# A change to a kernel

A Trainium2 kernel in raw Bass. Each change is traced through the code before it is run; then its result is given, and at the end why.

## The inputs

From the reference program:

~~~python
kernel_name = 'mk_sandwich_d1_jaxref_r4_fd27de'
_drawn_inputs = setup_inputs
def setup_inputs(seed: int=0):
    np.random.seed(seed)
    _w = jnp.asarray
    def _L0_attn_setup():
        import jax, jax.numpy as jnp
        import numpy as np
        key = jax.random.key(seed)
        k1, k2, k3 = jax.random.split(key, 3)
        B, L, D = (8, 1024, 256)
        s = 1.0 / np.sqrt(D)
        return {'x': jax.random.normal(k1, (B, L, D), dtype=jnp.float32), 'Wg': jax.random.normal(k2, (D, D), dtype=jnp.float32) * s, 'bg': jnp.zeros((D,), dtype=jnp.float32), 'Wo': jax.random.normal(k3, (D, D), dtype=jnp.float32) * s, 'bo': jnp.zeros((D,), dtype=jnp.float32)}
    _L0_attn_in = _L0_attn_setup()
    def _L0_ffn_setup():
        import jax, jax.numpy as jnp
        import numpy as np
        E = 8
        C = 320
        D = 256
        H = 1024
        B, S = (4, 512)
        key = jax.random.key(seed)
        ks = jax.random.split(key, 12)
        sc = 0.02
        return {'input': jax.random.normal(ks[0], (B, S, D), jnp.float32), 'router_w': jax.random.normal(ks[1], (D, E), jnp.float32) * sc, 'router_b': jnp.zeros((E,), jnp.float32), 'w1': jax.random.normal(ks[2], (E, D, H), jnp.float32) * sc, 'b1': jnp.zeros((E, H), jnp.float32), 'w2': jax.random.normal(ks[3], (E, H, D), jnp.float32) * sc, 'b2': jnp.zeros((E, D), jnp.float32), 'ow1': jax.random.normal(ks[4], (D, H), jnp.float32) * sc, 'ob1': jnp.zeros((H,), jnp.float32), 'ow2': jax.random.normal(ks[5], (H, D), jnp.float32) * sc, 'ob2': jnp.zeros((D,), jnp.float32)}
    _L0_ffn_in = _L0_ffn_setup()
    _d = {'L0_attn_x': _L0_attn_in['x'], 'L0_attn_Wg': _L0_attn_in['Wg'], 'L0_attn_bg': _L0_attn_in['bg'], 'L0_attn_Wo': _L0_attn_in['Wo'], 'L0_attn_bo': _L0_attn_in['bo'], 'L0_ffn_router_w': _L0_ffn_in['router_w'], 'L0_ffn_router_b': _L0_ffn_in['router_b'], 'L0_ffn_w1': _L0_ffn_in['w1'], 'L0_ffn_b1': _L0_ffn_in['b1'], 'L0_ffn_w2': _L0_ffn_in['w2'], 'L0_ffn_b2': _L0_ffn_in['b2'], 'L0_ffn_ow1': _L0_ffn_in['ow1'], 'L0_ffn_ob1': _L0_ffn_in['ob1'], 'L0_ffn_ow2': _L0_ffn_in['ow2'], 'L0_ffn_ob2': _L0_ffn_in['ob2']}
    _x0 = _d['L0_attn_x']
    _d['L0_attn_x'] = jax.random.normal(jax.random.fold_in(jax.random.key(seed), 1), (16, 1024, 256), dtype=_x0.dtype)
    del _x0
    return _d
def setup_inputs(seed=0):
    import zlib
    import numpy as np
    out = dict(_drawn_inputs(seed))
    spreads = {'L0_attn_bg': (0.0, 0.1),
     'L0_attn_bo': (0.0, 0.1),
     'L0_ffn_router_b': (0.0, 0.1),
     'L0_ffn_b1': (0.0, 0.1),
     'L0_ffn_b2': (0.0, 0.1),
     'L0_ffn_ob1': (0.0, 0.1),
     'L0_ffn_ob2': (0.0, 0.1)}
    factors = {}
    for name, (base, spread) in spreads.items():
        noise = np.random.default_rng([zlib.crc32(name.encode()), seed]).standard_normal(out[name].shape)
        drawn = base * np.exp(spread * noise) if base else spread * noise
        out[name] = jnp.asarray(drawn.astype(out[name].dtype))
    for name, factor in factors.items():
        out[name] = (out[name] * factor).astype(out[name].dtype)
    return out
~~~

## The kernel

This version passes the check below. Parts that the changes do not touch are left out, as marked.

~~~python
from contextlib import ExitStack
import concourse.bass as bass
from concourse import mybir
ALU = mybir.AluOpType
ACT = mybir.ActivationFunctionType
F32 = mybir.dt.float32
F32R = mybir.dt.float32r
BF16 = mybir.dt.bfloat16
I32 = mybir.dt.int32
AX_X = mybir.AxisListType.X
P = 128
D = 256
DC = D // P
H = 1024
HC = H // P
E = 8
C = 320
TG = 4
GT = TG * P
ROW = D + 3
PITCH = 260
# ... lines 22 to 27 stand in the diff
def grp(i, u, k):
    return i + (u + k) // 2, (u + k) % 2
def cnt(g, n, k):
    return g[0] * (2 * n) + (g[1] * n + k)
def landed(g, n=1):
# ... lines 33 to 38 stand in the diff
    B, L, _ = x.shape
    N = B * L
    NG = N // GT
    assert L == 2 * GT and Wg.shape == (D, D) and w1.shape == (E, D, H)
    out_rows = out.rearrange("b l d -> (b l) d")
    with ExitStack() as ctx:
        def sb(name, shape, dt=F32):
            return ctx.enter_context(nc.sbuf_tensor(name, shape, dt))
        def sem(name):
            return ctx.enter_context(nc.semaphore(name))
        def sems(name):
            return [sem(f"{name}{v}") for v in range(2)]
        xbuf = nc.dram_tensor("xbuf", [E * C, ROW], F32).ap()
        st = [sb(f"st{k}", [P, TG, 6]) for k in range(4)]
        stage = sb("stage", [P, 2, 2048])
        WgT = [sb(f"WgT_{p}", [P, DC, D], F32R) for p in ("hi", "lo")]
        WoT = [sb(f"WoT_{p}", [P, DC, D], F32R) for p in ("hi", "lo")]
        W1 = [[sb(f"W1_{p}{v}", [P, DC, H], F32R) for p in ("hi", "lo")] for v in range(2)]
        W2 = [[sb(f"W2_{p}{v}", [P, HC, D], F32R) for p in ("hi", "lo")] for v in range(2)]
        bias_rows = sb("bias_rows", [P, P])
        biasT = sb("biasT", [P, P])
        bo_b = sb("bo_b", [P, D])
        ob2_b = sb("ob2_b", [P, D])
        b2_b = sb("b2_b", [P, E, D])
# ... lines 63 to 67 left out
        xin = [sb(f"xin{v}", [P, TG, D]) for v in range(2)]
        xe = [xin[v][:].rearrange("p t d -> p (t d)")[:, 0:ET * PITCH].rearrange("p (t d) -> p t d", d=PITCH)
              for v in range(2)]
        tok = sb("tok", [P, TG, D])
# ... lines 72 to 77 left out
        hst_lo = sb("hst_lo", [P, DC, GT], F32R)
        att = sb("att", [P, TG, D])
        tok2 = sb("tok2", [P, TG, D])
        xfT_hi = sb("xfT_hi", [P, DC, GT], F32R)
        xfT_lo = sb("xfT_lo", [P, DC, GT], F32R)
        hid = [sb(f"hid{v}", [P, GT]) for v in range(2)]
        hid_hi = [sb(f"hid_hi{r}", [P, GT], F32R) for r in range(4)]
        hid_lo = [sb(f"hid_lo{r}", [P, GT], F32R) for r in range(4)]
        late = [W1[0][p][:].rearrange("p c h -> p (c h)") for p in range(2)]
        def hid_of(j, p, tail=False):
# ... lines 88 to 94 stand in the diff
            return buf[:].rearrange("p t d -> p (t d)").rearrange("p (c n) -> p c n", c=DC)
        W_raw = [outt[n][:, DC:2 * DC, :] for n in range(2)]
        xn_raw = [by_feature(ysb), by_feature(tok2)]
        xf_raw = by_feature(ysb)
        x1 = [sb(f"x1_{v}", [P, TG, PITCH]) for v in range(2)]
        rw = sb("rw", [P, DC, 2 * E], F32R)
        rw_raw = sb("rw_raw", [P, DC, 2 * E])
        neg_bg = sb("neg_bg", [P, DC])
        rb_b = sb("rb_b", [P, E])
        first = sb("first", [P, E])
# ... lines 105 to 112 left out
        rstd = {k: sb(f"rstd{k}", [P, TG]) for k in (0, 1, 3)}
        nmr = {k: sb(f"nmr{k}", [P, TG]) for k in (0, 1, 3)}
# ... lines 115 to 126 left out
        psT = ctx.enter_context(nc.psum_tensor("psT", [P, DC, GT], F32))
# ... lines 128 to 130 left out
        psA_t = psA[:].rearrange("p a (t d) -> p (a t) d", d=D)
        psY_t = psY[:].rearrange("p a (t d) -> p (a t) d", d=D)
        last_sum = (psY_t[:, 0, :], psA_t[:, 0, :], psY_t[:, 2, :])
        logitsT = psT[0:2 * E, 0, :]
        logits = psT[:, 1, 0:P].rearrange("p (t e) -> p t e", t=TG)
        ranks = psA[:, 1, 0:TG * E].rearrange("p (t e) -> p t e", t=TG)
        s_x_in = sems("s_x_in")
# ... lines 138 to 155 left out
        s_rw_hi = sem("s_rw_hi")
        s_rw_lo = sem("s_rw_lo")
        s_ow_hi = sem("s_ow_hi")
        s_ow_lo = sem("s_ow_lo")
        s_biasT = sem("s_biasT")
        s_st = [sem(f"s_st{k}") for k in range(4)]
        s_ag = [sem(f"s_ag{k}") for k in range(4)]
        s_ve = [sem(f"s_ve{k}") for k in range(4)]
        s_rs = [sem(f"s_rs{k}") for k in range(4)]
        s_nm = [sem(f"s_nm{k}") for k in range(4)]
# ... lines 166 to 171 stand in the diff
        s_keep = sem("s_keep")
        s_ngx = sem("s_ngx")
        s_scan = sem("s_scan")
        s_h_hi = sem("s_h_hi")
        s_h_lo = sem("s_h_lo")
        s_wo = sem("s_wo")
        s_att = sem("s_att")
        s_u = sem("s_u")
        s_x1 = sem("s_x1")
        s_tok2 = sem("s_tok2")
# ... lines 182 to 194 left out
        s_scat = sems("s_scat")
# ... lines 196 to 203 left out
        s_st_out = sems("s_st_out")
        s_we = [sems(f"s_we{m}_") for m in (1, 2)]
        s_we_hi = sem("s_we_hi")
        s_we_lo = sem("s_we_lo")
        s_xe = sems("s_xe")
        s_oidx = sem("s_oidx")
        s_pre = sem("s_pre")
        s_fin = sems("s_fin")
# ... lines 212 to 215 left out
        def stage_w1():
            return stage[:, 0, :].rearrange("p (c h) -> p c h", c=DC)
        def stage_w2():
            return stage[:, 1, :].rearrange("p (c d) -> p c d", c=HC)
        @block.sync
        def _(sp):
            def load(g):
                i, v = g
                sp.dma_start(xin[v][:], x[i, v * GT:(v + 1) * GT, :].rearrange("(t p) d -> p t d", p=P))\
                    .then_inc(s_x_in[v], 16)
# ... lines 226 to 237 left out
            for dst, src in ((bo_b[:], bo), (ob2_b[:], ob2), (rb_b[:], router_b)):
                sp.dma_start(dst, src.partition_broadcast(P)).then_inc(s_w["bcast"], 16)
# ... lines 240 to 247 left out
            def load_w1(e):
                i, v = e
                sp.dma_start(stage_w1(), w1[i * 2 + v].rearrange("(c p) h -> p c h", p=P)).then_inc(s_we[0][v], 16)
            def load_w2(e):
                i, v = e
                sp.dma_start(stage_w2(), w2[i * 2 + v].rearrange("(c p) d -> p c d", p=P)).then_inc(s_we[1][v], 16)
            def store(g):
                i, v = g
                t0 = sure(g)
                sp.wait_ge(s_out, cnt(g, 1, 1))
# ... lines 258 to 295 stand in the diff
                rows = xbuf.rearrange("(e c) w -> e c w", c=C)[ei]
                full = (C // P) * P
                sp.dma_start(xe[v][:, 0:C // P, 0:ROW], rows[0:full].rearrange("(t p) c -> p t c", p=P))\
                    .then_inc(s_xe[v], 16)
                sp.dma_start(xe[v][0:C - full, C // P, 0:ROW], rows[full:C]).then_inc(s_xe[v], 16)
            sp.wait_ge(s_we_hi, 4)
            sp.wait_ge(s_we_lo, 4)
            load_w1((0, 1))
            for v in range(2):
                sp.wait_ge(s_scat[v], landed((NG // 2 - 1, 0), TG))
# ... lines 306 to 309 left out
            load_w2((0, 1))
            def estep(i, u):
# ... lines 312 to 316 left out
                load_w1(far)
# ... lines 318 to 321 left out
                load_w2(far)
            for u in range(2):
                estep(0, u)
            with sp.Fori(1, E // 2 - 1) as i:
# ... lines 326 to 328 left out
        def _(pool):
# ... lines 330 to 339 left out
            pool.memset(zrow[:, D:D + 1], NOWHERE)
            pool.iota(first[:], pattern=[[-1, E]], base=E, channel_multiplier=0, allow_small_or_imprecise_dtypes=True)
            pool.iota(row0[:], pattern=[[C, E]], base=-1, channel_multiplier=0, allow_small_or_imprecise_dtypes=True)
            pool.iota(id_int[:], pattern=[[GT, 2], [P, TG]], base=0, channel_multiplier=1).then_inc(s_const, 1)
            pool.wait_ge(s_const, 1)
            for v in range(2):
                pool.tensor_copy(x1[v][:, :, D:D + 1], id_int[:, v, :].unsqueeze(2)).then_inc(s_id, 1)
            def deviation(k, g, n, extra=0, t0=0):
                pool.wait_ge(s_ve[k], cnt(g, 1, 1) + extra)
                pool.tensor_tensor(rstd[k][:, t0:n], veps[k][:, t0:n], mhalf[:, t0:n], ALU.pow).then_inc(s_rs[k], 1)
                pool.wait_ge(s_rs[k], cnt(g, 1, 1) + extra)
                pool.tensor_tensor(nmr[k][:, t0:n], nmean[k][:, t0:n], rstd[k][:, t0:n], ALU.mult).then_inc(s_nm[k], 1)
            def norm0(g):
# ... lines 353 to 362 stand in the diff
                i, v = g
                pool.wait_ge(s_nm[2], cnt(g, 1, 1))
                pool.wait_ge(s_idx, cnt(g, 1, 1))
                pool.sem_inc(s_held, 1)
                for t in tiles:
                    pool.indirect_dma_start(out=xbuf, out_offset=bass.IndirectOffsetOnAxis(idx[v][:, t:t + 1], 0),
                                            in_=x1[v][:, t, 0:ROW], in_offset=None, bounds_check=E * C - 1,
                                            oob_is_err=False).then_inc(s_scat[v], 16)
            def renumber(g):
                i, v = g
                if live(grp(i, v, -2), NG):
                    pool.wait_ge(s_scat[v], landed(grp(i, v, -2), TG))
                    pool.sem_inc(s_held, 1)
                    pool.tensor_scalar(x1[v][:, :, D:D + 1], x1[v][:, :, D:D + 1], float(2 * GT), None, ALU.add)\
                        .then_inc(s_id, 1)
            def deviation2(g):
                i, v = g
                pool.wait_ge(s_ve[2], cnt(g, 1, 1))
                pool.tensor_tensor(x1[v][:, :, D + 1:D + 2], veps[2][:].unsqueeze(2), mhalf[:].unsqueeze(2), ALU.pow)\
                    .then_inc(s_rs[2], 1)
                pool.wait_ge(s_rs[2], cnt(g, 1, 1))
                pool.tensor_tensor(x1[v][:, :, D + 2:D + 3], nmean[2][:].unsqueeze(2), x1[v][:, :, D + 1:D + 2], ALU.mult)\
                    .then_inc(s_nm[2], 1)
            def norm2(g):
# ... lines 387 to 392 left out
                pool.sem_inc(s_held, 1)
                for t in range(TG):
                    last = pool.tensor_scalar(tok2[:, t, :], x1[v][:, t, 0:D], x1[v][:, t, D + 1:D + 2],
                                              x1[v][:, t, D + 2:D + 3], ALU.mult, ALU.add)
                last.then_inc(s_tok2, 1)
            def state_lo(g):
                i, v = g
                pool.wait_ge(s_wo, cnt(g, 2, 0))
                for c in range(DC):
                    pool.wait_ge(s_h_hi, cnt(g, 2, c + 1))
                    pool.tensor_tensor(hst_lo[:, c, :], hst[v][:, c, :], hst_hi[:, c, :].bitcast(F32), ALU.subtract)\
# ... lines 404 to 415 stand in the diff
                    dispatch(now, range(TG))
                if live(far, NG):
                    state_lo(far)
            def overflow_lo(m, q, beside, n):
                W = (W1, W2)[m]
                for half in range(2):
                    cols = slice(q * 1024 + half * 512, q * 1024 + (half + 1) * 512)
                    hi = W[1][0][:].rearrange("p a b -> p (a b)")[:, cols]
                    dst = W[1][1][:].rearrange("p a b -> p (a b)")[:, cols]
                    pool.wait_ge(s_ow_hi, 2 * m + q + 1)
                    pool.wait_ge(beside, n)
                    pool.tensor_tensor(dst, stage[:, m, cols], hi.bitcast(F32), ALU.subtract).then_inc(s_ow_lo, 1)
            def first_step(now, nxt, far):
                overflow_lo(1, 0, s_att, cnt(nxt, 2, 1))
                deviation(1, nxt, TG)
                norm0(far)
# ... lines 432 to 435 left out
            def second_step(prev, now, nxt, far):
                norm0(far)
                deviation(3, prev, TG, t0=sure(prev))
                deviation(1, nxt, TG)
                renumber(nxt)
                norm2(nxt)
                dispatch(now, range(TG))
                state_lo(far)
            deviation(0, (0, 0), TG)
            deviation(0, (0, 1), TG)
            overflow_lo(0, 0, s_scan, 2)
            deviation(1, (0, 0), TG)
            overflow_lo(0, 1, s_x1, 1)
            deviation2((0, 0))
# ... lines 450 to 460 stand in the diff
                    pool.wait_ge(s_out, cnt(grp(i, v, -2), 1, 1) + NG)
                    pool.wait_ge(s_oidx, cnt(grp(i, v, -2), 1, 1))
                else:
                    pool.wait_ge(s_scat[v], landed((NG // 2 - 1, v), TG))
                    pool.wait_ge(s_out, cnt((NG // 2 - 1, v), 1, 1))
                pool.wait_ge(s_tok2, cnt(e, 1, 1) + NG)
                pool.sem_inc(s_held, 1)
                pool.tensor_copy(x1[v][:, 0:ET, 0:D + 1], xe[v][:, 0:ET, 0:D + 1]).then_inc(s_pre, 1)
            def rows_of(e):
                i, v = e
                pool.wait_ge(s_pre, cnt(e, 1, 1))
                if live(grp(i, v, -2), E):
                    pool.wait_ge(s_fin[v], landed(grp(i, v, -2), ET))
                pool.sem_inc(s_held, 1)
                pool.tensor_copy(oidx[v][:].unsqueeze(2), x1[v][:, 0:ET, D:D + 1]).then_inc(s_oidx, 1)
# ... lines 476 to 480 left out
            def store_rows(e):
# ... lines 482 to 484 left out
                pool.sem_inc(s_held, 1)
                for t in range(ET):
                    store_tile(v, t)
            def last_deviation(t):
                e, c = (E // 2 - 1, 1), slice(t, t + 1)
                pool.wait_ge(s_ve[3], cnt(e, 1, 1) + NG + t)
                pool.tensor_tensor(rstd[3][:, c], veps[3][:, c], mhalf[:, c], ALU.pow).then_inc(s_rs[3], 1)
            def last_store(t):
                pool.wait_ge(s_oidx, cnt((E // 2 - 1, 1), 1, 1))
                pool.wait_ge(s_tail_out, t + 1)
                pool.sem_inc(s_held, 1)
# ... lines 496 to 510 left out
            for v in range(2):
                pool.wait_ge(s_st_out[v], landed((NG // 2 - 1, 0)))
            estep(0, 1)
            with pool.Fori(1, E // 2 - 1) as i:
# ... lines 515 to 525 left out
            for v in range(2):
                pool.wait_ge(s_fin[v], landed((E // 2 - 1, 0), ET))
        @block.scalar
        def _(act):
            act.wait_ge(s_warm, 1)
            act.activation(warm[:], warm[:], ACT.Sigmoid)
            act.sem_inc(s_xn_hi, 2 * DC)
            act.sem_inc(s_h_hi, 2 * DC)
            act.sem_inc(s_xf_hi, DC)
            act.sem_inc(s_hid_hi, HC)
# ... lines 536 to 548 left out
            def norm1(g):
                act.wait_ge(s_nm[1], cnt(g, 1, 1))
                act.wait_ge(s_att, cnt(g, 2, 2))
                for t in range(TG):
                    last = act.activation(att[:, t, :], att[:, t, :], ACT.Identity, bias=nmr[1][:, t:t + 1],
                                          scale=rstd[1][:, t:t + 1])
                last.then_inc(s_u, 1)
            def norm3(g, n, base=0, t0=0):
                act.wait_ge(s_nm[3], cnt(g, 1, 1) + base)
                act.wait_ge(s_y, cnt(g, 2, 2) + 2 * base)
                for t in range(t0, n):
                    last = act.activation(ysb[:, t, :], ysb[:, t, :], ACT.Identity, bias=nmr[3][:, t:t + 1],
                                          scale=rstd[3][:, t:t + 1])
                last.then_inc(s_z, 1)
            def xn_hi(g):
                act.wait_ge(s_gate, cnt(g, 2, 0))
                for c in range(DC):
                    act.wait_ge(s_T0, cnt(g, 2, c + 1))
                    act.activation(xnT_hi[:, c, :], psT[:, c, :], ACT.Copy).then_inc(s_xn_hi, 1)
# ... lines 568 to 579 left out
            def xf_hi(g, n, base=0, turned=psT):
# ... lines 581 to 593 left out
            def weights_hi(e, j):
                i, v = e
                m, q = j // 4, j % 4
                if q == 0:
                    act.wait_ge(s_we[m][v], landed(e))
                dst = (W1, W2)[m][v][0][:].rearrange("p a b -> p (a b)")
                act.activation(dst[:, q * 512:(q + 1) * 512], stage[:, m, q * 512:(q + 1) * 512], ACT.Copy)\
                    .then_inc(s_we_hi, 1)
            def step(i, u):
                now, nxt, far = grp(i, u, 0), grp(i, u, 1), grp(i, u, 2)
                run, up, ahead = live(now, NG), live(nxt, NG), live(far, NG)
                def hidden(js):
                    if run:
                        for j in js:
                            relu(now, j, GT, biasT[:, OB1 + j:OB1 + j + 1], at=sure(now) * P)
                if not up:
                    logits_out(now)
                hidden(range(0, 1))
                if up and run:
                    logits_out(now)
                hidden(range(1, 2))
                norm3(grp(i, u, -1), TG, t0=sure(grp(i, u, -1)))
                hidden(range(2, 4))
                if ahead:
                    xn_hi(far)
                if up:
                    norm1(nxt)
                hidden(range(4, 5))
                if not ahead:
                    for j in range(4 * u, 4 * u + 4):
                        weights_hi((0, 0), j)
                hidden(range(5, 6))
                if ahead:
                    sigmoid(far)
                hidden(range(6, 8))
                if up:
                    xf_hi(nxt, GT)
                if ahead:
                    state_hi(far)
# ... lines 633 to 669 left out
            def overflow_hi(m, q):
                dst = (W1, W2)[m][1][0][:].rearrange("p a b -> p (a b)")
                act.wait_ge(s_w[("ow1", "ow2")[m]], 16)
                act.activation(dst[:, q * 1024:(q + 1) * 1024], stage[:, m, q * 1024:(q + 1) * 1024], ACT.Copy)\
                    .then_inc(s_ow_hi, 1)
            def xn_copy(g, cs):
                for c in cs:
                    act.wait_ge(s_T0, cnt(g, 2, c + 1))
                    act.activation(xn_raw[g[1]][:, c, :], psT[:, c, :], ACT.Copy).then_inc(s_xn_raw, 1)
# ... lines 679 to 682 left out
            def first_norm0(g):
                act.wait_ge(s_nm[0], cnt(g, 1, 1))
                act.wait_ge(s_T0, cnt(g, 2, 0))
                for t in range(TG):
                    last = act.activation(tok[:, t, :], xin[g[1]][:, t, :], ACT.Identity, bias=nmr[0][:, t:t + 1],
                                          scale=rstd[0][:, t:t + 1])
                last.then_inc(s_tok, 1)
# ... lines 690 to 709 left out
            with act.Fori(1, NG // 2 - 1) as i:
                for u in range(2):
                    step(i, u)
            for u in range(2):
                step(NG // 2 - 1, u)
# ... lines 715 to 736 left out
            with act.Fori(1, E // 2 - 1) as i:
# ... lines 738 to 742 left out
        def _(dve):
# ... lines 744 to 748 left out
            dve.sem_inc(s_xn_lo, 2 * DC)
            dve.sem_inc(s_xf_lo, DC)
            dve.sem_inc(s_hid_lo, HC)
            def read_rows(k, src, n, t0=0):
                for t in range(t0, n):
                    last = dve.bn_stats(st[k][:, t, :], src(t))
                last.then_inc(s_st[k], 1)
            def moments(k, g, n, base=0, t0=0):
                dve.wait_ge(s_st[k], cnt(g, 1, 1) + base)
                dve.sem_inc(s_held_v, 1)
                for t in range(t0, n):
                    last = dve.bn_aggr(mv[k][:, t, :], st[k][:, t, :])
                last.then_inc(s_ag[k], 1)
                dve.wait_ge(s_nm[k], cnt(g, 1, 0) + base)
                dve.wait_ge(s_ag[k], cnt(g, 1, 1) + base)
                dve.tensor_scalar(veps[k][:, t0:n].unsqueeze(2), mv[k][:, t0:n, 1:2], EPS, None, ALU.add)
                dve.tensor_scalar(nmean[k][:, t0:n].unsqueeze(2), mv[k][:, t0:n, 0:1], -1.0, None, ALU.mult)\
                    .then_inc(s_ve[k], 1)
            def stats(k, src, g, n, base=0):
                read_rows(k, src, n)
# ... lines 769 to 776 stand in the diff
            def xn_lo(g):
                dve.wait_ge(s_gate, cnt(g, 2, 0))
                for c in range(DC):
                    dve.wait_ge(s_xn_hi, cnt(g, 2, c + 1))
                    dve.tensor_tensor(xnT_lo[:, c, :], psT[:, c, :], xnT_hi[:, c, :].bitcast(F32), ALU.subtract)\
# ... lines 782 to 790 stand in the diff
                    dve.wait_ge(s_h_lo, cnt(grp(i, v, -2), 2, 2))
                for c in cs:
                    gated(g, c)
                    scanned(g, c)
            def gated(g, c):
                dve.wait_ge(s_keep, cnt(g, 2, c + 1))
                dve.scalar_tensor_tensor(out=ngx[:, c, :], in0=keep[:, c, :], scalar=-1.0, in1=psT[:, c, :],
                                         op0=ALU.add, op1=ALU.mult).then_inc(s_ngx, 1)
            def scanned(g, c):
                i, v = g
# ... lines 801 to 806 left out
            def attended(g):
                for a in range(2):
                    dve.wait_ge(s_wo, cnt(g, 2, a + 1))
                    dve.tensor_tensor(att[:, 2 * a:2 * a + 2, :], psA_t[:, 2 * a:2 * a + 2, :],
                                      bo_b[:].unsqueeze(1).to_broadcast([P, 2, D]), ALU.add).then_inc(s_att, 1)
            def stats1(g):
                dve.wait_ge(s_att, cnt(g, 2, 2))
                stats(1, lambda t: att[:, t, :], g, TG)
            def residual1(g):
                i, v = g
# ... lines 817 to 822 stand in the diff
                i, v = g
                dve.wait_ge(s_z, cnt(g, 1, 1))
                if live(grp(i, v, -2), NG):
                    dve.wait_ge(s_st_out[v], landed(grp(i, v, -2)))
                t0 = sure(g)
                dve.tensor_tensor(outt[v][:, t0:TG, :], ysb[:, t0:TG, :], x1[v][:, t0:TG, 0:D], ALU.add)\
                    .then_inc(s_out, 1)
            def read_rows2a(g):
                dve.wait_ge(s_x1, cnt(g, 1, 1))
                read_rows(2, lambda t: x1[g[1]][:, t, 0:D], TG)
            def stats2(g):
                read_rows2a(g)
                moments(2, g, TG)
            def xf_lo(g, n, base=0, turned=psT):
# ... lines 837 to 864 left out
            def place(g):
# ... lines 866 to 880 left out
                if live(grp(i, v, -2), NG):
                    dve.wait_ge(s_scat[v], landed(grp(i, v, -2), TG))
# ... lines 883 to 887 left out
            def result(g, bias, n, base=0, t0=0):
# ... lines 889 to 891 left out
                if t0:
                    dve.tensor_tensor(ysb[:, t0:n, :], psY_t[:, t0:n, :], bias.to_broadcast([P, n - t0, D]), ALU.add)\
                        .then_inc(s_y, 2)
                    return
                for a in range(2):
                    k = min(n - 2 * a, 2)
                    dve.tensor_tensor(ysb[:, 2 * a:2 * a + k, :], psY_t[:, 2 * a:2 * a + k, :],
                                      bias.to_broadcast([P, k, D]), ALU.add).then_inc(s_y, 1)
            def read_rows3(g, n, base=0, t0=0):
                dve.wait_ge(s_y, cnt(g, 2, 2) + 2 * base)
                read_rows(3, lambda t: ysb[:, t, :], n, t0)
            def stats3(g, n, base=0, t0=0):
                read_rows3(g, n, base, t0)
                moments(3, g, n, base, t0)
            def weights_lo(e, j):
# ... lines 907 to 909 left out
                dst = (W1, W2)[m][v][1][:].rearrange("p a b -> p (a b)")[:, q * 512:(q + 1) * 512]
                dve.wait_ge(s_we_hi, cnt(e, 8, j + 1))
                dve.tensor_tensor(dst, stage[:, m, q * 512:(q + 1) * 512], hi.bitcast(F32), ALU.subtract)\
                    .then_inc(s_we_lo, 1)
            def norm2(g, src, n, base=0):
                i, v = g
                if base:
                    dve.wait_ge(s_xe[v], landed(g, 2))
# ... lines 918 to 920 left out
                for t in range(n):
                    last = dve.tensor_scalar(tok2[:, t, :], src[v][:, t, 0:D], src[v][:, t, D + 1:D + 2],
                                             src[v][:, t, D + 2:D + 3], ALU.mult, ALU.add)
                last.then_inc(s_tok2, 1)
            def residual3(e):
# ... lines 926 to 928 left out
                if live(grp(i, v, -2), E):
                    dve.wait_ge(s_fin[v], landed(grp(i, v, -2), ET))
                dve.sem_inc(s_held_v, 1)
                dve.tensor_tensor(outt[v][:, 0:ET, :], ysb[:, 0:ET, :], x1[v][:, 0:ET, 0:D], ALU.add)\
# ... lines 933 to 943 left out
            def last_out(e, t):
# ... lines 945 to 947 left out
                dve.scalar_tensor_tensor(out=outt[v][:, t, :], in0=ysb[:, t, :], scalar=rstd[3][:, t:t + 1],
                                         in1=x1[v][:, t, 0:D], op0=ALU.mult, op1=ALU.add).then_inc(s_tail_out, 1)
            def last_rows(e):
# ... lines 951 to 956 left out
                dve.wait_ge(s_fin[v], landed(grp(i, v, -2), ET))
# ... lines 958 to 961 left out
            def rows3(e, n):
                dve.wait_ge(s_nm[3], cnt(e, 1, 1) + NG)
                for t in range(n):
                    last = dve.tensor_scalar(ysb[:, t, :], ysb[:, t, :], rstd[3][:, t:t + 1], nmr[3][:, t:t + 1],
                                             ALU.mult, ALU.add)
                last.then_inc(s_z, 1)
            def step(i, u):
                now, nxt, far = grp(i, u, 0), grp(i, u, 1), grp(i, u, 2)
                run, up, ahead = live(now, NG), live(nxt, NG), live(far, NG)
                def low(*js):
# ... lines 972 to 977 stand in the diff
                    place(now)
                    low(1)
                else:
                    low(0, 1)
                if run and up:
                    choose(now)
# ... lines 984 to 994 stand in the diff
                if ahead:
                    xn_lo(far)
                if up:
                    residual1(nxt)
                    stats2(nxt)
                low(4, 5)
                if ahead:
                    recurrence(far)
                else:
                    if up:
                        norm2(nxt, x1, TG)
                    for j in range(4 * u, 4 * u + 4):
                        weights_lo((0, 0), j)
# ... lines 1008 to 1021 stand in the diff
                    result(now, ob2_b[:].unsqueeze(1), TG, t0=sure(now))
                if run and up:
                    stats3(now, TG, t0=sure(now))
            def first_step(now, nxt, far, next_x):
                dve.wait_ge(s_rw_hi, 1)
                dve.tensor_tensor(rw[:, :, E:2 * E], rw_raw[:, :, 0:E], rw[:, :, 0:E].bitcast(F32), ALU.subtract)\
                    .then_inc(s_rw_lo, 1)
                turned_lo(0, WgT)
                turned_lo(1, WoT)
                attended(nxt)
                dve.sem_inc(s_h_lo, DC)
                stats1(nxt)
                stats0(far)
# ... lines 1035 to 1040 left out
                stats0(next_x)
# ... lines 1042 to 1047 left out
            def second_step(prev, now, nxt, far, next_x):
# ... lines 1049 to 1067 left out
                read_rows0(next_x)
                low(7)
                xf_lo(nxt, GT)
                moments(0, next_x, TG)
# ... lines 1072 to 1077 left out
            def first_rows(k, dst, src, n=1):
                dve.wait_ge(s_nm[k], n)
                for t in range(TG):
                    last = dve.tensor_scalar(dst[:, t, :], src[:, t, 0:D], rstd[k][:, t:t + 1], nmr[k][:, t:t + 1],
                                             ALU.mult, ALU.add)
                return last
            stats0((0, 0))
            first_rows(0, tok, xin[0]).then_inc(s_tok, 1)
            dve.wait_ge(s_biasT, 1)
            dve.tensor_scalar(neg_bg[:], biasT[:, BG:BG + DC], -1.0, None, ALU.mult).then_inc(s_biasT, 1)
            dve.wait_ge(s_T0, DC)
            dve.tensor_copy(xn_raw[0][:, 1, :], psT[:, 1, :]).then_inc(s_xn_raw_v, 1)
            stats0((0, 1))
            recurrence((0, 0))
            dve.wait_ge(s_w["bcast"], 48)
            attended((0, 0))
            dve.sem_inc(s_h_lo, DC)
            stats1((0, 0))
            gated((0, 1), 0)
            first_rows(1, att, att).then_inc(s_u, 1)
            residual1((0, 0))
            stats2((0, 0))
            gated((0, 1), 1)
            scanned((0, 1), 0)
            norm2((0, 0), x1, TG)
            scanned((0, 1), 1)
# ... lines 1104 to 1110 stand in the diff
                step(*grp(NG // 2 - 2, u, 0))
            last_group = (NG // 2 - 1, 1)
            def estep(i, u):
                prev, now, nxt = grp(i, u, -1), grp(i, u, 0), grp(i, u, 1)
                for j in range(HC):
                    lo(now, j, C, EL1, tail=not live(nxt, E))
                    if j == 0:
                        if live(prev, E):
                            read_rows3(prev, ET, NG)
                        else:
                            read_rows3(last_group, TG)
                    if j == 1:
                        if live(prev, E):
                            moments(3, prev, ET, NG)
                        else:
                            moments(3, last_group, TG)
# ... lines 1127 to 1144 left out
            with dve.Fori(1, E // 2 - 1) as i:
# ... lines 1146 to 1151 left out
        def _(pe):
# ... lines 1153 to 1166 left out
            def split_product(dst, w, ws, r, rs, k, last_k):
                w_hi, w_lo = w[0][ws], w[1][ws]
                r_hi, r_lo = r[0][rs], r[1][rs]
                pe.matmul(dst, w_hi, r_hi, start=(k == 0), stop=False)
                pe.matmul(dst, w_hi, r_lo, start=False, stop=False)
                return pe.matmul(dst, w_lo, r_hi, start=False, stop=(k == last_k))
            ALL = slice(None)
            def transposes0(g):
                pe.wait_ge(s_tok, cnt(g, 1, 1))
                prev = grp(g[0], g[1], -2)
                if live(prev, NG):
                    pe.wait_ge(s_oh, cnt(prev, 1, 1))
                for c in range(DC):
                    for t in range(TG):
                        last = pe.transpose(psT[:, c, t * P:(t + 1) * P], tok[:, t, c * P:(c + 1) * P], ident[:])
                    last.then_inc(s_T0, 1)
# ... lines 1183 to 1206 left out
            def transposes1(g, n, base=0):
                pe.wait_ge(s_tok2, cnt(g, 1, 1) + base)
                if base == 0:
# ... lines 1210 to 1212 left out
                    elif live(g, NG):
# ... lines 1214 to 1218 left out
                for c in range(DC):
                    for t in range(n):
                        last = pe.transpose(psT[:, c, t * P:(t + 1) * P], tok2[:, t, c * P:(c + 1) * P], ident[:])
# ... lines 1222 to 1234 left out
            def logits_by_token(g):
                pe.wait_ge(s_lgT_sb, cnt(g, 1, 1))
                pe.sem_inc(s_held_pe, 1)
                pe.transpose(psT[:, 1, 0:P], lgT[:], ident[:]).then_inc(s_lg, 1)
# ... lines 1239 to 1254 left out
            def layer2(g, j, n, w, base=0, t0=0, tail=False):
                pe.wait_ge(s_hid_lo, cnt(g, HC, j + 1) + base)
                for t in range(t0, n):
                    tile = (ALL, slice(t * P, (t + 1) * P))
                    hi, lo_ = hid_of(j, 0, tail)[tile], hid_of(j, 1, tail)[tile]
                    dst = last_sum[t] if tail else psY_t[:, t, :]
                    pe.matmul(dst, hi, w[0][:, j, :], start=(j == 0 and (tail or t % 2 == 0)), stop=False,
                              skip_group_check=True)
                    pe.matmul(dst, hi, w[1][:, j, :], start=False, stop=False, skip_group_check=True)
                    last = pe.matmul(dst, lo_, w[0][:, j, :], start=False, stop=(j == HC - 1), skip_group_check=True)
# ... lines 1265 to 1267 left out
            def step(i, u):
                now, nxt, far = grp(i, u, 0), grp(i, u, 1), grp(i, u, 2)
                run, up, ahead = live(now, NG), live(nxt, NG), live(far, NG)
                if run:
                    pe.wait_ge(s_xf_hi, cnt(now, 2, 2))
                    pe.wait_ge(s_xf_lo, cnt(now, 2, 2))
                if run and not up:
                    route(now)
                    layer1(now, 0, GT, W1[1])
                    logits_by_token(now)
                    layer1(now, 1, GT, W1[1])
                elif run:
                    layer1(now, 0, GT, W1[1])
                    route(now)
                    layer1(now, 1, GT, W1[1])
                if up:
                    project(nxt, range(0, 2))
                    logits_by_token(now)
                    project(nxt, range(2, TG))
                for j in range(2, HC):
                    if run:
# ... lines 1289 to 1294 stand in the diff
                        layer2(now, j - 2, TG, W2[1])
                    if j == 5 and ahead:
                        gate(far)
                if up:
                    transposes1(nxt, TG)
                elif run:
                    transposes1((0, 0), ET, NG)
                if run:
                    layer2(now, HC - 2, TG, W2[1])
                    layer2(now, HC - 1, TG, W2[1])
            def gate_whole(g):
                if g[1]:
                    pe.wait_ge(s_att, cnt(g, 2, 0))
                for m in range(DC):
                    for k in range(DC):
                        if g[1]:
                            pe.wait_ge(s_xn_raw, 2 + k)
                        elif k:
# ... lines 1313 to 1402 left out
            keep_clock(3)
            project_whole(A, 0)
            project_whole(A, 1)
            pe.wait_ge(s_ngx, cnt(A, 2, 2))
            transposes0(B)
            keep_clock(2)
            gate_whole(B)
            keep_clock(4)
            keep_clock(24)
            project_whole(B, 0)
# ... lines 1413 to 1419 stand in the diff
                step(NG // 2 - 1, u)
            def estep(i, u):
                now, nxt = grp(i, u, 0), grp(i, u, 1)
                pe.wait_ge(s_we_lo, cnt(now, 8, 4))
                pe.wait_ge(s_xf_hi, cnt(now, 2, 2) + 2 * NG)
                pe.wait_ge(s_xf_lo, cnt(now, 2, 2) + 2 * NG)
                if not live(nxt, E):
                    for j in range(HC):
                        layer1(now, j, C, W1[u], EL1)
                        if j == 3:
# ... lines 1430 to 1453 left out
            with pe.Fori(1, E // 2 - 1) as i:
# ... lines 1455 to 1474 left out
~~~

## The check

Each version is built for the chip and then run in the instruction-level simulator with its race detector on. The run must end, and the outputs must be finite and agree with the reference within bounds. A version can fail by a data race, a semaphore race, a deadlock, NaN or inf, wrong values, a read of memory that it has not written, or a refusal by the build. The simulator fills memory that was never written with NaN and refuses most reads of bytes that still belong to an earlier tile.

## Change 1, to the kernel above

~~~diff
--- before.py
+++ after.py
@@ -22,6 +22,7 @@
 ET = -(-C // P)
 QUAD = P // TG
 SQ = 32
+PIPED = 6
 EPS = 1e-5
 NOWHERE = 1.0e6
 TIE = 2.0 ** -25
@@ -33,6 +34,8 @@
     return g[0] * (16 * n) + 16 * n
 def live(g, n):
     return not isinstance(g[0], int) or 0 <= 2 * g[0] + g[1] < n
+def piped(g):
+    return not isinstance(g[0], int) or 2 * g[0] + g[1] >= PIPED
 def sure(g):
     return C // P if isinstance(g[0], int) and 2 * g[0] + g[1] == 0 else 0
 def sandwich_kernel(nc, x, Wg, bg, Wo, bo, router_w, router_b, w1, b1, w2, b2, ow1, ob1, ow2, ob2, out):
@@ -88,7 +91,10 @@
             if tail and j >= 4:
                 return late[p][:, (j - 4) * GT:(j - 3) * GT]
             return (hid_hi, hid_lo)[p][j % 4]
-        tok_blocks = late[1][:, 0:TG * D].bitcast(F32).rearrange("p (t d) -> p t d", d=D)
+        tok_blocks = [stage[:, 1, v * TG * D:(v + 1) * TG * D].rearrange("p (t d) -> p t d", d=D) for v in range(2)]
+        x_ahead = stage[:, 0, 0:TG * D].rearrange("p (t d) -> p t d", d=D)
+        def xin_of(g):
+            return x_ahead if piped(g) else xin[g[1]]
         ysb = sb("ysb", [P, TG, D])
         outt = [sb(f"outt{v}", [P, TG, D]) for v in range(2)]
         def by_feature(buf):
@@ -166,6 +172,8 @@
         s_tok = sem("s_tok")
         s_T0 = sem("s_T0")
         s_blocks = sems("s_blocks")
+        s_x_ahead = sems("s_x_ahead")
+        s_held_sp = sem("s_held_sp")
         s_xn_hi = sem("s_xn_hi")
         s_xn_lo = sem("s_xn_lo")
         s_gate = sem("s_gate")
@@ -258,38 +266,56 @@
                 sp.dma_start(out[i, v * GT + t0 * P:(v + 1) * GT, :].rearrange("(t p) d -> p t d", p=P),
                              outt[v][:, t0:TG, :])\
                     .then_inc(s_st_out[v], 16)
+            def load_ahead(g):
+                i, v = g
+                if piped(grp(i, v, -1)):
+                    sp.wait_ge(s_tok, cnt(g, 1, 0))
+                sp.sem_inc(s_held_sp, 1)
+                sp.dma_start(x_ahead, x[i, v * GT:(v + 1) * GT, :].rearrange("(t p) d -> p t d", p=P))\
+                    .then_inc(s_x_ahead[v], 16)
             def exchange_blocks(g):
                 i, v = g
                 src = tok[:].rearrange("p t d -> p (t d)").rearrange("p (n c) -> p n c", c=P)
-                dst = tok_blocks.rearrange("p t d -> p (t d)").rearrange("p (n c) -> p n c", c=P)
+                dst = tok_blocks[v].rearrange("p t d -> p (t d)").rearrange("p (n c) -> p n c", c=P)
                 sp.wait_ge(s_tok, cnt(g, 1, 1))
+                sp.sem_inc(s_held_sp, 1)
+                sp.wait_ge(s_T0, cnt(grp(i, v, -1), 2, 0))
+                sp.sem_inc(s_held_sp, 1)
                 for a in range(P // SQ):
                     for b in range(P // SQ):
                         sp.dma_start(dst[a * SQ:(a + 1) * SQ, :, b * SQ:(b + 1) * SQ],
                                      src[b * SQ:(b + 1) * SQ, :, a * SQ:(a + 1) * SQ]).then_inc(s_blocks[v], 16)
-            def step(i, u, later=True):
-                prev, nxt, turn, far = grp(i, u, -1), grp(i, u, 1), grp(i, u, 2), grp(i, u, 3)
-                if later and live(turn, NG):
-                    exchange_blocks(turn)
+            def step(i, u):
+                prev, nxt, far, beyond = grp(i, u, -1), grp(i, u, 1), grp(i, u, 3), grp(i, u, 4)
+                if piped(beyond) and live(beyond, NG):
+                    load_ahead(beyond)
                 if live(prev, NG):
                     store(prev)
                 if live(far, NG):
                     sp.wait_ge(s_x1, cnt(nxt, 1, 1))
                     load(far)
+                    if piped(far):
+                        exchange_blocks(far)
             sp.wait_ge(s_x1, 1)
             load((1, 0))
-            step(0, 0, later=False)
+            step(0, 0)
             sp.wait_ge(s_ow_hi, 4)
             sp.wait_ge(s_ow_lo, 8)
             sp.wait_ge(s_l2, HC)
-            load_w1((0, 0))
-            load_w2((0, 0))
-            step(0, 1, later=False)
-            with sp.Fori(1, NG // 2 - 2) as i:
+            step(0, 1)
+            for u in range(2):
+                step(1, u)
+            with sp.Fori(2, NG // 2 - 2) as i:
                 for u in range(2):
                     step(i, u)
-            for u in range(4):
-                step(*grp(NG // 2 - 2, u, 0))
+            step(NG // 2 - 2, 0)
+            sp.wait_ge(s_tok, NG)
+            load_w1((0, 0))
+            step(NG // 2 - 2, 1)
+            sp.wait_ge(s_T0, 2 * NG)
+            load_w2((0, 0))
+            for u in range(2):
+                step(NG // 2 - 1, u)
             def load_rows(e):
                 i, v = e
                 ei = i * 2 + v
@@ -353,10 +379,14 @@
                 i, v = g
                 deviation(0, g, TG)
                 pool.wait_ge(s_nm[0], cnt(g, 1, 1))
-                pool.wait_ge(s_T0, cnt(g, 2, 0))
+                before = grp(i, v, -1)
+                if piped(before):
+                    pool.wait_ge(s_blocks[before[1]], landed((before[0] - PIPED // 2, before[1]), (P // SQ) ** 2))
+                else:
+                    pool.wait_ge(s_T0, cnt(g, 2, 0))
                 pool.sem_inc(s_held, 1)
                 for t in range(TG):
-                    last = pool.tensor_scalar(tok[:, t, :], xin[v][:, t, :], rstd[0][:, t:t + 1], nmr[0][:, t:t + 1],
+                    last = pool.tensor_scalar(tok[:, t, :], xin_of(g)[:, t, :], rstd[0][:, t:t + 1], nmr[0][:, t:t + 1],
                                               ALU.mult, ALU.add)
                 last.then_inc(s_tok, 1)
             def dispatch(g, tiles):
@@ -404,12 +434,17 @@
                         .then_inc(s_h_lo, 1)
             def step(i, u):
                 prev, now, nxt, far = grp(i, u, -1), grp(i, u, 0), grp(i, u, 1), grp(i, u, 2)
-                if live(far, NG):
-                    norm0(far)
+                beyond = grp(i, u, 3)
                 if live(prev, NG):
                     deviation(3, prev, TG, t0=sure(prev))
+                if not piped(far):
+                    norm0(far)
+                elif live(beyond, NG):
+                    norm0(beyond)
                 if live(nxt, NG):
                     deviation(1, nxt, TG)
+                    if piped(beyond) and not piped(far):
+                        norm0(beyond)
                     renumber(nxt)
                     norm2(nxt)
                 if live(now, NG):
@@ -450,11 +485,13 @@
             pool.wait_ge(s_xbuf0, 16)
             first_step((0, 0), (0, 1), (1, 0))
             second_step((0, 0), (0, 1), (1, 0), (1, 1))
-            with pool.Fori(1, NG // 2 - 1) as i:
+            for u in range(2):
+                step(1, u)
+            with pool.Fori(2, NG // 2 - 2) as i:
                 for u in range(2):
                     step(i, u)
-            for u in range(2):
-                step(NG // 2 - 1, u)
+            for u in range(4):
+                step(*grp(NG // 2 - 2, u, 0))
             def keep_rows(e):
                 i, v = e
                 if live(grp(i, v, -2), E):
@@ -769,8 +806,11 @@
                 moments(k, g, n, base)
             def read_rows0(g):
                 i, v = g
-                dve.wait_ge(s_x_in[v], landed(g))
-                read_rows(0, lambda t: xin[v][:, t, :], TG)
+                if piped(g):
+                    dve.wait_ge(s_x_ahead[v], landed((i - PIPED // 2, v)))
+                else:
+                    dve.wait_ge(s_x_in[v], landed(g))
+                read_rows(0, lambda t: xin_of(g)[:, t, :], TG)
             def stats0(g):
                 read_rows0(g)
                 moments(0, g, TG)
@@ -782,9 +822,9 @@
                         .then_inc(s_xn_lo, 1)
             def turn_blocks(g):
                 i, v = g
-                dve.wait_ge(s_blocks[v], landed((i - 2, v), (P // SQ) ** 2))
+                dve.wait_ge(s_blocks[v], landed((i - PIPED // 2, v), (P // SQ) ** 2))
                 for c in range(DC):
-                    dve.transpose(psT[:, c, :], tok_blocks[:, :, c * P:(c + 1) * P]).then_inc(s_T0, 1)
+                    dve.transpose(psT[:, c, :], tok_blocks[v][:, :, c * P:(c + 1) * P]).then_inc(s_T0, 1)
             def recurrence(g, cs=range(DC)):
                 i, v = g
                 if live(grp(i, v, -2), NG):
@@ -817,6 +857,8 @@
                 if live(grp(i, v, -2), NG):
                     dve.wait_ge(s_scat[v], landed(grp(i, v, -2), TG))
                     dve.wait_ge(s_out, cnt(grp(i, v, -2), 1, 1))
+                if piped(g):
+                    dve.wait_ge(s_x_in[v], landed(g))
                 dve.wait_ge(s_u, cnt(g, 1, 1))
                 dve.tensor_tensor(x1[v][:, :, 0:D], att[:], xin[v][:], ALU.add).then_inc(s_x1, 1)
             def residual2(g):
@@ -972,6 +1014,8 @@
                     if run:
                         for j in js:
                             lo(now, j, GT, at=sure(now) * P)
+                if piped(grp(i, u, 3)) and not piped(far):
+                    stats0(grp(i, u, 3))
                 if not up:
                     choose(now)
                     low(0)
@@ -984,11 +1028,11 @@
                 if up:
                     attended(nxt)
                     stats1(nxt)
+                if ahead and piped(far):
+                    turn_blocks(far)
                 if live(grp(i, u, -1), NG):
                     residual2(grp(i, u, -1))
                 low(2)
-                if ahead:
-                    turn_blocks(far)
                 if run and up:
                     place(now)
                 low(3)
@@ -1008,14 +1052,12 @@
                 low(6)
                 if run and not up:
                     norm2((0, 0), xe, ET, NG)
-                next_x = grp(i, u, 3)
+                next_x = grp(i, u, 4 if piped(grp(i, u, 3)) else 3)
                 if live(next_x, NG):
-                    read_rows0(next_x)
+                    stats0(next_x)
                 low(7)
                 if up:
                     xf_lo(nxt, GT)
-                if live(next_x, NG):
-                    moments(0, next_x, TG)
                 if run and not up:
                     xf_lo((0, 0), C, NG)
                 if run:
@@ -1104,7 +1146,9 @@
             dve.wait_ge(s_w["b2"], 16)
             first_step(*(grp(0, 0, k) for k in range(4)))
             second_step(*(grp(0, 0, k) for k in range(5)))
-            with dve.Fori(1, NG // 2 - 2) as i:
+            for u in range(2):
+                step(1, u)
+            with dve.Fori(2, NG // 2 - 2) as i:
                 for u in range(2):
                     step(i, u)
             for u in range(4):
@@ -1289,6 +1333,8 @@
                         layer1(now, j, GT, W1[1])
                         if j == 2:
                             pe.wait_ge(s_y, cnt(now, 2, 0))
+                    if j == 3 and ahead and not piped(far):
+                        transposes0(far)
                     if run:
                         if j == (3 if up else 2):
                             rank(now)
@@ -1413,7 +1459,9 @@
             first_transposes1(A, psY)
             first_step(A, B, (1, 0))
             second_step(A, B, (1, 0), (1, 1))
-            with pe.Fori(1, NG // 2 - 1) as i:
+            for u in range(2):
+                step(1, u)
+            with pe.Fori(2, NG // 2 - 1) as i:
                 for u in range(2):
                     step(i, u)
             for u in range(2):
~~~

### Trace

Step 1. Hunks in order.
- `PIPED = 6`, `piped(g)`: true for a symbolic or ≥6 group number n = 2i+v.
- `tok_blocks` moves from `late[1]` to two halves of `stage[:, 1]`. `x_ahead` is `stage[:, 0, 0:1024]`. `xin_of` picks the source.
- New semaphores `s_x_ahead[2]`, `s_held_sp`.
- Sync: `load_ahead`, two more waits in `exchange_blocks`, a reordered step, later `load_w1((0,0))`/`load_w2((0,0))`, new loop bounds.
- Pool: `norm0` waits on `s_blocks` when the previous group is piped, reads `xin_of(g)`, and runs up to one step earlier; bounds change.
- Vector: `read_rows0`, `turn_blocks`, `residual1` (new `s_x_in` wait), step order, `stats0` for n+4; bounds change.
- Tensor: `transposes0(far)` at j == 3 for unpiped groups; bounds change.

Step 2. Coverage, with NG = 32. Tensor's `Fori(2, 15)` plus its last two steps, and the other changed engines' `Fori(2, 14)` plus four, all cover steps 2..31 once `step(1,u)` is added.
- Stats: the prologue ends with group 4 (`second_step` gets k = 4). Step 2 does 5. Step 3 does 6 at its top and 7 near its end. Step n ≥ 4 does n+4, so step 27 does 31 and step 28 finds 32 not live.
- `norm0`: prologue to 3, step 2: 4, step 3: 5 and 6, step 4: 7, step 28: 31, step 29: none.
- Turning: Tensor takes 4 and 5 (steps 2, 3); Vector takes far = 6 (step 4) through 31 (step 29).
No group is missed or done twice, and the order is the same everywhere.

Step 3. Are `stage` bytes free when `x_ahead` and `tok_blocks` first write them? Sync still does `sp.wait_ge(s_ow_hi, 4)` and `sp.wait_ge(s_ow_lo, 8)` before `step(0, 1)`. `overflow_lo` increments twice per quarter, four quarters, so 8 means every printed staging read is over. The first `load_ahead`, group 6, is in `step(1,0)`, after it. Halves are 1024 fp32 words each and 2 × 1024 fills row 1 exactly. Both views are fp32, so dropping `.bitcast(F32)` is right. Closed.

Step 4. Single `x_ahead` buffer: can load n+1 overwrite group n while it is read? `load_ahead(7)` waits `s_tok` ≥ cnt((3,1),1,0) = 7, the `norm0` of group 6. That `norm0` follows `s_ve[0]`, hence Vector's `bn_stats` reads. Group 6 has no such wait, having no predecessor there. Vector waits `s_x_ahead[v]` ≥ landed((i-3, v)): group 6 gives 16, group 8 gives 32, group 31 (i = 15) gives 208, matching thirteen loads. Load 8 needs `s_tok` ≥ 8, so it cannot fill in for load 6's count. Pool's read is ordered after the load through Vector. Closed by `sp.wait_ge(s_tok, cnt(g, 1, 0))`.

Step 5. `tok` reuse. `norm0(6)` has before = 5, unpiped, so it waits `s_T0` ≥ 12: Tensor's transposes of 5 have finished. `norm0(7)` waits `s_blocks[0]` ≥ landed((0,0),16) = 256, all sixteen block DMAs of group 6. A full multiple is demanded, as the Trainium skill asks for DMA completion semaphores. Could exchange 8 contribute to that count? It needs `s_tok` ≥ 9, later than `norm0(7)`. Could it contribute to `turn_blocks(6)`'s wait for the same 256? Exchange 8 waits `s_T0` ≥ cnt((3,1),2,0) = 14, so the turning of 6 is complete. The same wait protects `tok_blocks[0]` from overwrite. The middle trip g = 20 asks for 38, meaning groups 0..18 are turned; this also holds.

Step 6. `s_T0` has two incrementing engines. Tensor brings it to 12; `turn_blocks(6)` follows `s_blocks`, which follows `s_tok` ≥ 7, which follows `norm0(6)`'s wait for 12. The increments are therefore ordered.

Step 7. The inserted `transposes0(far)` writes both `psT` banks at j == 3. Earlier users: the xf reads are past, because `step` waits `s_xf_hi`/`s_xf_lo`; the `logitsT` read precedes `s_lgT_sb`, waited in `logits_by_token`; the logits read by Vector is covered by the printed `pe.wait_ge(s_oh, cnt(prev, 1, 1))`, prev being now (group 2 or 3). The body of `choose` is left out, but this is the wait `transposes0` names for it. ACT takes bank 0 while Tensor writes bank 1, which the skill's bank rule allows. `gate(far)` comes at j == 5, after.

Step 8. `turn_blocks` moved ahead of `residual2` and `low(2)`. It still follows `choose(now)` on the same queue. `residual2` reads `ysb` and `x1`, not `psT`, so the move exposes no new PSUM reader. `place` still follows it, as it did.

Step 9. `xin` for piped groups now serves only `residual1`. Group 6: `load(6)` waits `s_x1` ≥ 5, so `residual1(4)` has read `xin[0]`. Vector waits `s_x_in[0]` ≥ landed((3,0)) = 64, the fourth load on that semaphore. Load 8 waits `s_x1` ≥ 7, after that read. With the new line the sum is ordered after the load; it closes.

Step 10. Deadlock at the transition, step 3.
- Vector begins with `stats0(6)`: it needs load 6 (Sync `step(1,0)`, at its top) and `s_nm[0]` ≥ 6, from Pool's `norm0(5)` deviation. Pool needs only `deviation(3, 2)` before that, fed by Vector's end of step 2. Good.
- Pool then runs `deviation(1, 4)`, needing `stats1(4)`, which Vector reaches without `norm0(6)`.
- `norm0(6)` waits `s_T0` ≥ 12; Tensor's j == 3 needs `s_tok` ≥ 6 and `s_oh` ≥ 4, both upstream.
- Vector's `residual1(4)` needs `s_u`, from Pool's `deviation(1,4)`, already done.
- `stats0(7)` needs load 7, gated by `norm0(6)`. Sync reaches it after `store(1)` and `s_x1` ≥ 4, both Vector step 2.

Step 11. Steady trip n. Pool's `norm0(n+3)` waits exchange n+2, issued in Sync step n-1 after `s_x1` ≥ n+1 (Vector step n-1), `s_tok` ≥ n+3 (Pool step n-1) and `s_T0` ≥ 2(n+1) (turn of group n, Vector step n-2). Vector's `turn_blocks(n+2)` in step n uses that exchange. `stats0(n+4)` near the end of step n needs `load_ahead(n+4)` in Sync step n, gated by `norm0(n+3)`, and `s_nm[0]` ≥ n+4 from the same `norm0`. No edge returns to a later Vector instruction. Merging `read_rows0` and `moments` adds no cycle.

Step 12. Ending. `sp.wait_ge(s_tok, NG)` = 32 is met by Pool step 28, so `load_w1` cannot hit a live `x_ahead`. `sp.wait_ge(s_T0, 64)` is met in Vector step 29, after which `load_w2` may take row 1. `weights_hi((0,0), ..)` uses row 0 in step 30 and row 1 in step 31; both loads are issued by then, since Sync waits only on step 29 events.

Step 13. Operands: `stage` is SBUF, legal for DMA, Pool and Vector; `xin_of` is indexed the same way for tensor or view. Three semaphores are added; their total cannot be formed from the printed lines. `late` simply loses a user.

Step 14. Nothing found fails. The riskiest new access is the sixteen-DMA write into `tok_blocks[v]` in `stage`, closed by `sp.wait_ge(s_T0, cnt(grp(i, v, -1), 2, 0))`; next is the moved Tensor write of `psT`, closed by `s_oh`. Remaining doubt lies in the omitted body of `choose`. The forecast is a pass.

Verdict before the run: it passes the check (chance of passing: 87 in 100).

### Result

The version passed the check. It also gave the right result on a Trainium2 chip.

## Why change 1 passed

A near version deadlocked:

~~~text
DeadlockException: Deadlock detected!
simulate(): machine quiescent with 37 timeline(s) still parked — deadlock:
  core 0 I-1494: parked on SemWait { wait: SyncWait { sync_type: semaphore, id: 187, ant_name: Some("s_l1"), wait_mode: sem_ge_reg, wait_value: None, wait_reg: Some("Activation_tmp_1491") }, receive_overhead_ns: 4 }
  core 0 I-2816: parked on SemWait { wait: SyncWait { sync_type: semaphore, id: 101, ant_name: Some("s_x_in1"), wait_mode: sem_ge_imm, wait_value: Some(48), wait_reg: None }, receive_overhead_ns: 7 }
[cut]
~~~

From that version to this one:

~~~diff
--- before.py
+++ after.py
@@ -269,5 +269,6 @@
             def load_ahead(g):
                 i, v = g
-                sp.wait_ge(s_tok, cnt(g, 1, 0))
+                if piped(grp(i, v, -1)):
+                    sp.wait_ge(s_tok, cnt(g, 1, 0))
                 sp.sem_inc(s_held_sp, 1)
                 sp.dma_start(x_ahead, x[i, v * GT:(v + 1) * GT, :].rearrange("(t p) d -> p t d", p=P))\
~~~

The fragile place is the entry into the early loads. In Sync `step(1, 0)`, `far` is group 5 and `beyond` is group 6, so `load_ahead` of 6 stands before `load(far)` of 5 on one in-order instruction stream. If load 6 waited `s_tok` ≥ `cnt((3, 0), 1, 0)` = 6, it would need `norm0` of group 5. That needs group 5's statistics, which `read_rows0` starts only after `s_x_in[1]` reaches `landed((2, 1))` = 48, the third load on it: load 5, still queued behind the wait. Nothing breaks that ring.

`if piped(grp(i, v, -1)):` removes the wait for group 6 alone, whose predecessor 5 reads `xin[1]`, not `x_ahead`. It guards nothing there; the earlier `s_ow_hi` and `s_ow_lo` waits free the staging bytes. From group 7 on the wait is needed, and its producer, `norm0` of the previous group, uses an early load already issued.

The near version's message shows I-2816 parked on `s_x_in1` with value 48, exactly load 5's count; the instruction is likely group 5's `read_rows0`, since its engine is not printed. The `s_l1` wait on Activation is likely downstream, and the list is cut. The rule, that a wait may not stand before the issue of its own producer in one stream, comes from the code, and the message agrees.

The trace in hindsight. The forecast was right. Step 4 decided it, with "Group 6 has no such wait, having no predecessor there", and step 10 used load 6 at the top of Sync `step(1,0)`. Neither said that load 5 is queued behind it, so the ring the guard prevents was not named.

Step 10 is false in "needs `s_u`, from Pool's `deviation(1,4)`, already done": `norm1` on the scalar engine increments `s_u`, after `xn_hi(far)`, so Tensor's transposes of group 5 also come first. They need `s_tok` ≥ 6, so no ring follows. Step 1 is also false in "two more waits in `exchange_blocks`": the diff adds one wait there, on `s_T0`, and two `sp.sem_inc(s_held_sp, 1)` lines. The other counts hold when recomputed.

The doubt over the omitted `choose` body rested on left-out lines; the simulator pass and the correct chip run show no fault from it.

To carry over. When a load is hoisted ahead of others on one issuing queue, check the first hoisted trip: its reuse wait must not need a load that the same queue issues later, and the first trip may have no earlier user to wait for.
